# A change to a kernel

A Trainium2 kernel in raw Bass. Each change is traced through the code before it is run; then its result is given, and at the end why.

## The inputs

The reference program's inputs, by name, type and shape:

~~~text
x: float32 [6250, 512]
src: int32 [100000]
dst: int32 [100000]
L0_gnn_t_emb: float32 [256]
L0_gnn_W: float32 [512, 512]
L0_gnn_b: float32 [512]
L0_gnn_Wt: float32 [256, 512]
L0_gnn_bt: float32 [512]
L1_gnn_Wl1: float32 [512, 512]
L1_gnn_Wr1: float32 [512, 512]
L1_gnn_b1: float32 [512]
L1_gnn_Wl2: float32 [512, 512]
L1_gnn_Wr2: float32 [512, 512]
L1_gnn_b2: float32 [512]
~~~

## The kernel

This version passes the check below. Parts that the changes do not touch are left out, as marked.

~~~python
import concourse.bass as bass
from concourse import mybir
from contextlib import ExitStack
def gnn_resnorm(nc, x, src, dst, t_emb, w0, b0, wt, bt, wl1t, wr1t, b1, wl2t, wr2t, b2, out):
    fp32, bf16 = mybir.dt.float32, mybir.dt.bfloat16
    i32, i16 = mybir.dt.int32, mybir.dt.int16
    ALU, ACT = mybir.AluOpType, mybir.ActivationFunctionType
    N, D = x.shape
    E = src.shape[0]
    P = 128
    T = -(-N // P)
    TAIL = N - (T - 1) * P
# ... lines 13 to 18 left out
    assert WT + 1 <= WIN_BITS
    CH = 2
    GROUP = CH * P
    SLOTS = 8
    HR = 4
    FRONT = SLOTS * GROUP
    REAL = -(-(FRONT + E) // GROUP)
    NBLK = -(-REAL // SLOTS)
    NG = NBLK * SLOTS
    assert NBLK % 2 == 0
    STEP = 2 * FRONT
    NC = NG * CH
    QC = 8
    CQ = NC // QC
    NW = NG // HR
    assert NW < P
    SB = -(-NG // P)
    PR = 1
    SUMS = 2
    HID = 2
    LAG = 3
    FIN_AT, DEV_AT, NORM_AT = 3, 4, 6
    NL = 3
    EC = -(-E // P)
    CAP = 23
    NODE = 4
    DW = P // NODE
    KEYS = NODE * T
    CB = 4
    TX = T + 1
    WX = 2 * TX
    PAD = 20000
    MOST = FRONT + CAP * EC
    B0MAX = 2 * (MOST // STEP)
    CCOLS = -(-MOST // P) + CB
    CTILES = T + 3
    BATCH_BITS = 2 ** 11 - 1
    BLOCK_BITS = 255
    assert NL * NBLK <= BLOCK_BITS
    assert DW * (-(-CCOLS // CB) + 1) <= BATCH_BITS
    XL = 2 + -(-(T - 2) // 8)
    SORT_GAP, LOADS_GAP = 3600, 7600
    ROUNDS_PER_HALF, ROUNDS_PER_END = 4 / 3, 0.64
    assert MOST < 2 ** 15 and NW + 1 < P
    COUNT_BLOCKS = DW // 2
    BATCHES, AHEAD = 4, 2
    assert BATCHES == 2 * AHEAD
    DENSE_BLOCKS = -(-T // 2)
    OWN0 = 2 * DENSE_BLOCKS
    assert COUNT_BLOCKS + DENSE_BLOCKS + B0MAX < NBLK and OWN0 + 1 < CTILES
    GMAX = DW * (-(-CCOLS // CB) + 1)
    TWOS = [(t, min(2, T // 7 - t % (T // 7))) for t in range(T) if t % (T // 7) % 2 == 0]
    PAIRS = len(TWOS) // 7
    DVE_PAIRS = 2
    assert len(TWOS) == 7 * PAIRS
    HB = 34
    EPAD = NG * GROUP
    NB, BT = 7, T // 7
    assert EC % HB == 0 and NB * BT == T and EC // HB % 2 == 1
    assert CQ * QC == NC and CQ <= P and EPAD > FRONT + P * EC
    ctx = ExitStack()
    with ctx:
        def sb(name, shape, dt, scope=ctx):
            return scope.enter_context(nc.sbuf_tensor(name, shape, dt))
        def pb(name, shape, dt):
            return ctx.enter_context(nc.psum_tensor(name, shape, dt))
        def sem(name):
            return ctx.enter_context(nc.semaphore(name))
        src_rows = nc.dram_tensor("src_rows", [NG, GROUP], i32, kind="Internal").ap()
        dst_rows = nc.dram_tensor("dst_rows", [NG, GROUP], i32, kind="Internal").ap()
        table0 = nc.dram_tensor("table0", [T * P, D], fp32, kind="Internal").ap()
        rows32 = [nc.dram_tensor(f"rows32_{n}", [T * P, D], fp32, kind="Internal").ap() for n in range(1, NL)]
        tables = [table0] + rows32
        X = sb("X", [P, T, D], fp32)
        idx_tab = sb("idx_tab", [P, (NBLK + 2) * SLOTS * CH], i16)
        dst_tab = sb("dst_tab", [P, NC], i16)
        dst_end = sb("dst_end", [P, 2 * CH], fp32)
        win_base = sb("win_base", [P, WT + 2], fp32)
        ended = sb("ended", [1, 1 + NG], i32)
        halves = sb("halves", [1, 2 + NW], i32)
        end_at = sb("end_at", [1, WT + 1], i32)
        dst_rel = sb("dst_rel", [P, (NBLK + 1) * SLOTS * CH], bf16)
        rooted = sb("rooted", [1, 2 + NW], i32)
        b_all = sb("b_all", [P, D], fp32)
        ones = sb("ones", [P, P], fp32)
# ... lines 104 to 142 left out
        assert 4 * NC <= 4 * SLOTS * CH * H
# ... lines 144 to 160 left out
        rooted_w = sb("rooted_w", [P, 2], fp32, mid)
        rooted_f = sb("rooted_f", [P, 2], fp32, mid)
# ... lines 163 to 188 left out
        before = sb("before", [P, P], fp32, sort)
# ... lines 190 to 214 left out
        hbuf = sb("hbuf", [P, HID, D], fp32)
# ... lines 216 to 218 left out
        aggT_ps = pb("aggT_ps", [P, D], fp32)
# ... lines 220 to 227 left out
        names = """edges_copied pad_made dst_loaded x_loaded consts_made oh_ready oh_used hist_done deg_made
# ... lines 229 to 232 left out
            mean_ready squares_made rstd_ready norm_ready x_stored h_stored h_ready x_reloaded idx_copied
# ... lines 234 to 236 left out
        S = {n: sem(n) for n in names}
# ... lines 238 to 258 left out
        def each_block(eng, b0, L, part, step=1):
# ... lines 260 to 282 left out
        def hidden(t1):
            return hbuf[:, :, :].rearrange("p b d -> p (b d)")[:, bass.ds((t1 % HID) * D, D)]
# ... lines 285 to 292 left out
        def rooted_before(which, b):
            return nc.values_load_multi_w_load_instructions(
                rooted[0:1, bass.ds(b * (SLOTS // HR), SLOTS // HR + 1)], engines=[which], min_val=0, max_val=T,
# ... lines 296 to 320 left out
        def _(sp):
# ... lines 322 to 378 left out
            load_weights(0, w0, "wl_loaded")
            def store_x(t):
                t1 = nc.s_assert_within(t + 1, 1, T, skip_runtime_bounds_check_because="a tile of the graph")
                sp.wait_ge(S["norm_ready"], t1)
                sp.dma_start(rows32[0][rows_of(t1), :], tile_of_x(t1)).then_inc(S["x_stored"], 16)
            with sp.Fori(0, T // 2) as t:
                store_x(t)
            sp.wait_ge(S["c_taken"], DW + 2)
            load_weights(1, wr1t, "wr_loaded")
            with sp.Fori(T // 2, T) as t:
                store_x(t)
            load_weights(0, wl1t, "wl_loaded")
            sp.wait_ge(S["x_stored"], 16 * T)
            with sp.Fori(0, T) as t:
                t1 = nc.s_assert_within(t + 1, 1, T, skip_runtime_bounds_check_because="a tile of the graph")
                sp.wait_ge(S["h_ready"], t1)
                sp.wait_ge(S["h_stored"], t1 * 16 + 16 * (HID + LAG - 1))
                sp.dma_start(rows32[1][rows_of(t1), :], hidden(t1)).then_inc(S["h_stored"], 16)
                sp.dma_start(tile_of_x(t1), rows32[0][rows_of(t1), :]).then_inc(S["x_reloaded"], 16)
            load_weights(0, wl2t, "wl_loaded")
            with sp.Fori(0, T - 2) as t:
                t1 = nc.s_assert_within(t + 1, 1, T - 2, skip_runtime_bounds_check_because="the full tiles after the first")
                sp.wait_ge(S["norm_ready"], t1 + T)
                sp.dma_start(out[bass.ds(t1 * P, P), :], tile_of_x(t1)).then_inc(S["out_stored"], 16)
            sp.wait_ge(S["norm_ready"], 2 * T - 1)
            sp.dma_start(out[(T - 1) * P:N, :], X[0:TAIL, T - 2, :]).then_inc(S["out_stored"], 16)
            sp.wait_ge(S["norm_ready"], 2 * T)
            sp.dma_start(out[0:P, :], X[:, T - 1, :]).then_inc(S["out_stored"], 16)
            sp.wait_ge(S["out_stored"], 16 * T)
        @block.gpsimd
        def _(pool):
            nc.gpsimd.memset(hpad[0:1, :], PAD).then_inc(S["pad_made"], 1)
            nc.gpsimd.memset(X[:, T - 2, :], 0.0).then_inc(S["x_tail_zero"], 1)
            nc.gpsimd.memset(lifted[:, :], float(T * P))
            nc.gpsimd.iota(iota_lo[:, :, :], [[1, P], [0, HB]], base=0, channel_multiplier=0,
                           allow_small_or_imprecise_dtypes=True)
            nc.gpsimd.memset(zeros[:, :], 0.0)
            nc.gpsimd.memset(ones[:, :], 1.0)
            nc.gpsimd.memset(ended[0:1, 0:1], 0)
            nc.gpsimd.memset(halves[0:1, 0:1], 0)
            nc.gpsimd.memset(rooted[0:1, 0:1], 0)
            nc.gpsimd.memset(counts[:, T:CTILES, :], 0)
            nc.gpsimd.iota(iota_key[:, :], [[1, KEYS]], base=0, channel_multiplier=0,
                           allow_small_or_imprecise_dtypes=True)
            nc.gpsimd.iota(win_base[:, 0:WT + 1], [[H, WT + 1]], base=0, channel_multiplier=0,
                           allow_small_or_imprecise_dtypes=True)
            nc.gpsimd.memset(win_base[:, WT + 1:WT + 2], float(H))
            nc.gpsimd.memset(eps[:, :], EPS)
            nc.gpsimd.memset(ident[:, :], 0.0)
            nc.gpsimd.iota(iota_row[:, :], [[1, P]], base=0, channel_multiplier=0,
                           allow_small_or_imprecise_dtypes=True).then_inc(S["consts_made"], 1)
            pool.wait_ge(S["consts_made"], 1)
            nc.gpsimd.affine_select(out=lifted[:, :], in_=lifted[:, :], compare_op=ALU.is_ge, fill=0.0, base=-CAP,
                                    pattern=[[0, 1]], channel_multiplier=1)
            nc.gpsimd.affine_select(out=ident[:, :], in_=ident[:, :], compare_op=ALU.not_equal, fill=1.0, base=0,
                                    pattern=[[-1, P]], channel_multiplier=1).then_inc(S["consts_made"], 1)
            pool.wait_ge(S["hist_done"], 1)
            nc.gpsimd.iota(key_base[:, :], [[KEYS, DW + 1]], base=-P * T, channel_multiplier=0,
                           allow_small_or_imprecise_dtypes=True)
            nc.gpsimd.iota(iota_w[:, :], [[1, WX]], base=0, channel_multiplier=0,
                           allow_small_or_imprecise_dtypes=True)
            nc.gpsimd.affine_select(out=node_mask[:, :], in_=ones[:, 0:DW + 1], compare_op=ALU.is_gt, fill=0.0, base=0,
                                    pattern=[[NODE, DW + 1]], channel_multiplier=-1)
            nc.gpsimd.iota(iota_s[:, :], [[P, SB]], base=0, channel_multiplier=1,
                           allow_small_or_imprecise_dtypes=True).then_inc(S["consts_made"], 1)
            pool.wait_ge(S["order_known"], 1)
            with pool.If(pool.value_load(unsorted[0:1, 0:1], min_val=0, max_val=EPAD) > 0):
                pool.wait_ge(S["edges_copied"], 8 * 16)
                nc.gpsimd.affine_select(out=before[:, :], in_=ones[:, :], compare_op=ALU.is_gt, fill=0.0, base=0,
                                        pattern=[[1, P]], channel_multiplier=-1)
                nc.gpsimd.affine_select(out=not_before[:, :], in_=ones[:, :], compare_op=ALU.is_ge, fill=0.0, base=0,
                                        pattern=[[-1, P]], channel_multiplier=1).then_inc(S["sort_consts"], 1)
                last_edge = pool.to_reg(FRONT + E - 1)
                with pool.Fori(0, EC) as c:
                    pool.wait_ge(S["sort_placed"], c + 1)
                    for k, rows in enumerate((src_rows, dst_rows)):
                        pool.sem_inc(S["sort_taken"], 1)
                        nc.gpsimd.indirect_dma_start(
                            out=rows.rearrange("g (e a) -> (g e) a", a=1),
                            out_offset=bass.IndirectOffsetOnAxis(ap=place_i[:, 0:1], axis=0),
                            in_=edge_val[:, k:k + 1], in_offset=None,
# ... lines 460 to 466 left out
            for L in range(NL):
                if L == 0:
                    table_stored(pool)
                elif L == 1:
                    pool.wait_ge(S["x_stored"], 16 * T)
                else:
                    pool.wait_ge(S["h_stored"], 16 * (T + HID + LAG))
# ... lines 474 to 489 left out
        def _(dve):
            v = nc.vector
            count = [0]
            def link(ins):
                count[0] += 1
                ins.then_inc(S["chain"], 1)
                dve.wait_ge(S["chain"], count[0])
            dve.sem_inc(S["prod_read"], PR + LAG)
            dve.sem_inc(S["agg_ready"], 1)
            dve.sem_inc(S["root_added"], 1 + LAG)
            dve.sem_inc(S["x_biased"], LAG)
            dve.sem_inc(S["mean_ready"], LAG)
            dve.sem_inc(S["rstd_ready"], LAG)
            dve.wait_ge(S["dst_loaded"], 16 * 8)
            dve.wait_ge(S["consts_made"], 2)
            link(v.tensor_scalar(late_ext[:, :], dst_nat[:, :], float(P), lifted[:, 0:1], ALU.is_lt, ALU.mult))
# ... lines 506 to 514 left out
            v.tensor_copy(unsorted[0:1, 0:1], aggT_ps[0:1, 0:1]).then_inc(S["order_known"], 1)
# ... lines 516 to 536 left out
            def group_starts():
# ... lines 538 to 541 left out
                link(v.tensor_tensor_scan(end_w[:, :], ones[:, 0:WX], n_of, 0.0, ALU.mult, ALU.add))
                link(v.tensor_scalar(grp_f[:, 0, :], end_w[:, :], float(FRONT), None, ALU.add))
# ... lines 544 to 547 left out
                v.tensor_scalar(start_blk[:, :], first_i[0:1, 1:2], 2.0, None, ALU.mult).then_inc(S["start_made"], 1)
                v.tensor_scalar(first_f[:, 0:1], first_i[:, 1:2], float(2 * SLOTS), None, ALU.mult)
                link(v.tensor_scalar(first_f[:, 1:2], first_i[:, 1:2], float(2 * SLOTS // HR), None, ALU.mult))
                dve.wait_ge(S["consts_made"], 3)
            def sort_edges():
                dve.wait_ge(S["order_known"], 1)
                with dve.If(dve.value_load(unsorted[0:1, 0:1], min_val=0, max_val=EPAD) > 0):
                    dve.wait_ge(S["sort_loaded"], 32)
                    dve.wait_ge(S["sort_consts"], 1)
                    v.tensor_scalar(sort_tile_i[:, :], sort_dst[:, :], float(P), lifted[:, 0:1], ALU.is_lt,
                                    ALU.mult).then_inc(S["sort_made"], 1)
# ... lines 559 to 566 left out
                    v.tensor_scalar(sort_skip[:, :], sort_tile[:, :], float(WX), float(2 * EPAD), ALU.is_ge,
                                    ALU.mult).then_inc(S["sort_done"], 1)
                    dve.wait_ge(S["sort_done"], 1)
                    with dve.Fori(0, EC) as c:
                        col = bass.ds(c, 1)
                        v.tensor_scalar(sort_oh[:, :], iota_w[:, :], sort_tile[:, col], None,
                                        ALU.is_equal).then_inc(S["sort_oh_made"], 1)
                        v.tensor_copy(edge_val[:, 0:1], sort_src[:, col])
                        v.tensor_copy(edge_val[:, 1:2], sort_dst[:, col])
                        dve.wait_ge(S["sort_ranked"], c + 1)
                        v.tensor_tensor(sort_at[:, 0, :], aggT_ps[:, 0:WX], grp_f[:, 0, :],
                                        ALU.add).then_inc(S["sort_read"], 1)
                        dve.wait_ge(S["sort_read"], c * 3 + 1)
                        v.scalar_tensor_tensor(sort_at[:, 1, :], sort_at[:, 0, :], 1.0, sort_oh[:, :], ALU.mult, ALU.mult,
                                               accum_out=place[:, :]).then_inc(S["sort_read"], 1)
                        dve.wait_ge(S["sort_read"], c * 3 + 2)
                        v.tensor_tensor(place_i[:, :], place[:, :], sort_skip[:, col],
                                        ALU.add).then_inc(S["sort_read"], 1)
                        dve.wait_ge(S["sort_read"], c * 3 + 3)
                        dve.sem_inc(S["sort_placed"], 1)
                        dve.wait_ge(S["sort_counted"], c + 1)
                        dve.wait_ge(S["sort_scattered"], (c + 1) * 32)
                    dve.sem_inc(S["sort_done"], 1)
                dve.nop()
            def row_numbers():
                dve.wait_ge(S["rows_loaded"], 32)
                v.tensor_scalar(drow_f[0:CQ, :, :], drow_nat[0:CQ, :, :], float(-P), None, ALU.add)
                v.tensor_scalar(src_f[0:CQ, :, :], src_nat[0:CQ, :, :], 0.0, float(N - 1), ALU.max,
                                ALU.min).then_inc(S["rows_cast"], 1)
            def ends_and_rounds():
                link(v.tensor_copy(grp_i[:, :], grp_f[:, 1, 2:WX]))
                link(v.tensor_scalar(grp_s[:, :], grp_i[:, :], 8, None, ALU.arith_shift_right))
                v.tensor_scalar(half_last[:, :], iota_s[:, 0:1], float(HR), float(HR - 1), ALU.mult, ALU.add)
                link(v.tensor_tensor(rooted_f[:, 0:1], iota_s[:, 0:1], first_f[:, 1:2], ALU.subtract))
                v.tensor_scalar(rooted_f[:, 1:2], rooted_f[:, 0:1], 0.0, float(T), ALU.is_ge, ALU.mult)
                link(v.tensor_scalar(end_g[:, :], grp_s[:, :], first_f[:, 0:1], float(REAL - 1), ALU.max, ALU.min))
                v.tensor_copy(end_at[0:1, 0:WT], end_g[0:1, :])
                v.tensor_copy(end_at[0:1, WT:WT + 1], end_g[0:1, 0:1])
                for q in range(SB):
                    v.tensor_scalar(pick[:, q, :], end_g[:, :], iota_s[:, q:q + 1], 0.0, ALU.is_le,
                                    ALU.add, accum_out=ended_s[:, q:q + 1])
                v.tensor_scalar(pick[:, SB, :], end_g[:, :], half_last[:, :], 0.0, ALU.is_le, ALU.add,
                                accum_out=ended_h[:, :])
                link(v.tensor_scalar(pick[:, SB + 1, 0:T], end_g[:, :].rearrange("p (t h) -> p t h", h=2)[:, :, 1],
                                     half_last[:, :], 0.0, ALU.is_le, ALU.add, accum_out=ended_t[:, :]))
                link(v.tensor_scalar(rooted_w[:, 0:1], rooted_f[:, 0:1], ROUNDS_PER_HALF, 1.0 + ROUNDS_PER_HALF,
                                     ALU.mult, ALU.add))
                link(v.scalar_tensor_tensor(rooted_w[:, 0:1], ended_h[:, :], -ROUNDS_PER_END, rooted_w[:, 0:1], ALU.mult, ALU.add))
                link(v.tensor_scalar(rooted_i[:, :], rooted_w[:, 0:1], 0.0, float(T), ALU.max, ALU.min))
                link(v.tensor_copy(rooted_w[:, 1:2], rooted_i[:, :]))
                link(v.tensor_tensor(rooted_w[:, 0:1], ended_t[:, :], rooted_w[:, 1:2], ALU.max))
                v.tensor_tensor(rooted_w[:, 0:1], rooted_w[:, 0:1], rooted_f[:, 1:2], ALU.min).then_inc(S["ended_made"], 1)
            def biases():
                dve.wait_ge(S["bias_ps"], 1)
                dve.wait_ge(S["consts_made"], 2)
                v.tensor_copy(bin_row[0:1, :], selfT_ps[0:1, :]).then_inc(S["b0_made"], 1)
            def tile_end_counts():
                dve.wait_ge(S["ended_ps"], 1)
                v.tensor_copy(ended[0:1, 1:1 + NG], hist_ps[0:1, 0:NG])
                v.tensor_tensor_scan(rooted[0:1, 1:2 + NW], ones[0:1, 0:1 + NW], aggT_ps[0:1, 0:1 + NW], 0.0, ALU.mult, ALU.max)
                v.tensor_copy(halves[0:1, 1:2 + NW], aggT_ps[0:1, P:P + 1 + NW])
                v.tensor_copy(ended_f[0:1, :], hist_ps[0:1, 0:SB * P]).then_inc(S["ended_copied"], 1)
            def column_numbers():
                dve.wait_ge(S["tabs_made"], 2)
                link(v.tensor_copy(iota_ps[:, 0:H], iota_row[:, 0:H]))
            def relative_targets():
                dve.wait_ge(S["tabs_made"], 2)
                dve.wait_ge(S["base_ps"], 1)
                link(v.tensor_copy(dst_tab[:, :], dst_f[:, :]))
                link(v.scalar_tensor_tensor(
                    dst_f[:, CH:NC].rearrange("p (g j) -> p g j", j=CH),
                    hist_ps[:, 0:NG - 1].unsqueeze(2).to_broadcast([P, NG - 1, CH]), -float(H),
                    dst_f[:, CH:NC].rearrange("p (g j) -> p g j", j=CH), ALU.mult, ALU.add))
                v.tensor_scalar(dst_rel[:, 0:NC], dst_f[:, :], -1.0, float(H), ALU.max,
                                ALU.min).then_inc(S["rel_made"], 1)
                dve.wait_ge(S["rel_made"], 1)
            def ranges():
                dve.wait_ge(S["ranges_ps"], 1)
                whole = dense_f[0:1, 0, :]
                pos = dense_f[0:1, 1, :]
                link(v.tensor_scalar(whole[:, 0:1], unsorted[0:1, 0:1], 1.0, None, ALU.min))
                link(v.tensor_scalar(whole[:, 1:2], whole[:, 0:1], -1.0, 1.0, ALU.mult, ALU.add))
                link(v.tensor_scalar(pos[:, :], dense_rng_ps[0:1, 0:DW + 1], whole[:, 1:2], None, ALU.mult))
                v.tensor_scalar(whole[:, 2:3], end_w[0:1, 1:2], whole[:, 0:1], None, ALU.mult)
                link(v.tensor_scalar(dense_i[:, 0, :], pos[:, :], float(FRONT), None, ALU.add))
                link(v.tensor_scalar(dense_f[0:1, 2, :], pos[:, :], whole[:, 2:3], float(FRONT + P - 1), ALU.add, ALU.add))
                v.tensor_copy(dense_i[:, 1, :], dense_f[0:1, 2, :])
                link(v.tensor_scalar(dense_i[:, 2, :], dense_i[:, 0, :], 7, None, ALU.arith_shift_right))
                link(v.tensor_scalar(dense_i[:, 3, :], dense_i[:, 1, :], 7, None, ALU.arith_shift_right))
                link(v.tensor_tensor(dense_i[:, 1, 0:DW], dense_i[:, 3, 1:DW + 1], dense_i[:, 2, 0:DW], ALU.subtract))
                link(v.tensor_scalar(dense_i[:, 0, 0:DW], dense_i[:, 1, 0:DW], CB - 1, None, ALU.add))
                link(v.tensor_scalar(dense_i[:, 1, 0:DW], dense_i[:, 0, 0:DW], 2, None, ALU.arith_shift_right))
                link(v.tensor_copy(dense_f[0:1, 3, 0:DW], dense_i[:, 1, 0:DW]))
                v.memset(dense_f[0:1, 4, 0:1], 0.0)
                link(v.tensor_tensor_scan(dense_f[0:1, 4, 1:DW + 1], ones[0:1, 0:DW], dense_f[0:1, 3, 0:DW], 0.0, ALU.mult,
                                          ALU.add))
                v.tensor_copy(dense_first[:, :], dense_f[0:1, 4, :])
                pairs = dense_seq[:, :].rearrange("a (w k) -> a w k", k=2)
                v.tensor_copy(pairs[:, :, 0], dense_f[0:1, 4, :])
                v.tensor_copy(dense_f[0:1, 6, DW:DW + 1], dense_f[0:1, 4, DW:DW + 1])
                link(v.scalar_tensor_tensor(dense_f[0:1, 6, 0:DW], dense_f[0:1, 4, 0:DW], float(AHEAD),
# ... lines 668 to 670 left out
                v.scalar_tensor_tensor(dense_shift[:, :], dense_f[0:1, 4, :], float(-CB), dense_f[0:1, 5, :], ALU.mult,
# ... lines 672 to 674 left out
            for first, many in TWOS[0:DVE_PAIRS]:
                t = first + 1
                v.tensor_scalar(stage[:, 0, t, :], X[:, t, :], dinv[:, t:t + 1], None, ALU.mult).then_inc(S["staged_dve"], 1)
# ... lines 678 to 690 left out
            def dense_columns():
# ... lines 692 to 694 left out
                link(v.scalar_tensor_tensor(key[:, :], dst_tab[:, 0:CCOLS], float(T), key[:, :], ALU.mult, ALU.add))
# ... lines 696 to 721 left out
            def own_rows(L, r):
                if L == 1:
                    dve.wait_ge(S["root_ready"], r + (T * (L - 1) + 1))
                    v.tensor_tensor(tile_of_x(r), root_ps[:, :], b_all[:, :],
                                    ALU.add).then_inc(S["root_added"], 1)
                else:
                    v.tensor_tensor(tile_of_x(r), b_all[:, :], tile_of_x(r),
                                    ALU.add).then_inc(S["b2_added"], 1)
                    dve.wait_ge(S["b2_added"], r)
                    dve.wait_ge(S["root_ready"], r + (T * (L - 1) + 1))
                    v.tensor_tensor(tile_of_x(r), root_ps[:, :], tile_of_x(r),
                                    ALU.add).then_inc(S["root_added"], 1)
            def finish(L, t1):
                if L > 0:
                    dve.wait_ge(S["root_added"], t1 + (T * (L - 1) + 1 + LAG))
                else:
                    dve.wait_ge(S["x_biased"], t1 + LAG)
                dve.wait_ge(S["prod_ready"], t1 + (T * L + LAG))
                scale = column((dinv, rcnt, rcnt)[L], t1)
                if L == 1:
                    v.scalar_tensor_tensor(tile_of_x(t1), product(L, t1), scale, tile_of_x(t1), ALU.mult,
                                           ALU.add).then_inc(S["prod_read"], 1)
                    return
                v.scalar_tensor_tensor(tile_of_x(t1), product(L, t1), scale, tile_of_x(t1), ALU.mult, ALU.add,
                                       accum_out=column(sums, t1)).then_inc(S["prod_read"], 1)
                dve.wait_ge(S["prod_read"], t1 + (T * L + PR + LAG))
                v.tensor_scalar(column(sums, t1), column(sums, t1), -1.0 / D, None,
                                ALU.mult).then_inc(S["mean_ready"], 1)
# ... lines 750 to 765 left out
            def own_part(t1):
                dve.wait_ge(S["agg_ready"], t1 * 2 + 1)
                v.scalar_tensor_tensor(agg[:, :], tile_of_x(t1), column(dinv, t1), agg[:, :], ALU.mult,
# ... lines 769 to 771 left out
            def norm(L, t1):
                ends = L // 2 * T
                dve.wait_ge(S["root_taken"], t1 + (ends + LAG))
                v.reciprocal(column(root, t1), column(root, t1)).then_inc(S["rstd_ready"], 1)
                dve.wait_ge(S["rstd_ready"], t1 + (ends + LAG))
                v.tensor_scalar(tile_of_x(t1), tile_of_x(t1), column(sums, t1), column(root, t1), ALU.add,
                                ALU.mult).then_inc(S["norm_ready"], 1)
# ... lines 779 to 788 left out
            for L in range(NL):
# ... lines 790 to 795 left out
                        add_halves(L, w1, 0)
                    with dve.Else():
                        targets_of_end(L, w1, w1 + 1, w1 + 1)
                        add_halves(L, w1, 1)
                        if L == 0:
                            own_part(tile_at(w1, 0))
                        if L != 1:
                            with dve.If(w1 > NORM_AT):
                                norm(L, tile_at(w1, NORM_AT))
                            dve.nop()
                    dve.nop()
                def half_block(which, cols, read, times):
                    dve.wait_ge(read, times)
                    v.tensor_tensor(
                        oh[:, which * HR:(which + 1) * HR, :, :].rearrange("p n j e -> p (n j) e"),
                        iota_ps[:, 0:H].unsqueeze(1).to_broadcast([P, HR * CH, H]),
                        dst_rel[:, cols].unsqueeze(2).to_broadcast([P, HR * CH, H]),
                        ALU.is_equal).then_inc(S["oh_made"], 1)
                def groups(i, b):
                    ends = halves_before(mybir.EngineType.DVE, b)
                    if L > 0:
                        rounds = rooted_before(mybir.EngineType.DVE, b)
                    for half in range(2):
                        if L > 0:
                            each(dve, rounds[half], rounds[half + 1], lambda r: own_rows(L, r), T)
                        else:
                            with dve.If(i < COUNT_BLOCKS):
                                count_edges(nc.s_assert_within(i, 0, COUNT_BLOCKS - 1,
                                                               skip_runtime_bounds_check_because="asked just here"), half)
                            dve.nop()
                        half_block(1 - half, bass.ds(b * (SLOTS * CH) + (half + 1) * HR * CH, HR * CH),
                                   slot_read[(SLOTS - 1, HR - 1)[half]], i + free_again((SLOTS - 1, HR - 1)[half], L, half))
                        each(dve, ends[half], ends[half + 1], window_end)
                if L == 0:
                    targets_of_end(0, 0, 1, 1)
                    half_block(0, bass.ds(b0 * (SLOTS * CH), HR * CH), slot_read[HR - 1], free_again(HR - 1, L, 0))
                    dve.wait_ge(S["b0_all_ps"], 1)
                    table_stored(dve)
                    dense_columns()
                    first_batches()
                if L == 1:
                    dve.wait_ge(S["x_stored"], 16 * T)
                elif L == 2:
                    dve.wait_ge(S["x_reloaded"], 16 * T)
                if L > 0:
                    dve.wait_ge(S["b_loaded"], 16 * L)
                each_block(dve, b0, L, groups)
                if L == 1:
                    finish(L, T - 1)
                    finish(L, T)
                else:
                    norm(L, T - 2)
                    finish(L, T - 1)
                    norm(L, T - 1)
                    finish(L, T)
                    norm(L, T)
        @block.scalar
        def _(act):
            a = nc.scalar
            act.sem_inc(S["h_stored"], 16 * (HID + LAG))
            act.sem_inc(S["aggT_ready"], LAG)
            act.sem_inc(S["c_taken"], 2)
            act.sem_inc(S["squares_made"], LAG)
            act.sem_inc(S["root_taken"], LAG)
            load_columns(act, dst_next, 1)
            act.wait_ge(S["consts_made"], 1)
            a.activation(sqsum[:, 0:1], eps[:, 0:1], ACT.Sqrt)
            act.wait_ge(S["deg_made"], 1)
            a.activation(dinv[:, :], dinv[:, :], ACT.Sqrt).then_inc(S["deg_made"], 1)
            act.wait_ge(S["deg_made"], 3)
            act.wait_ge(S["x_loaded"], 16 * XL)
            def edge_tables():
                act.wait_ge(S["src_ps"], 1)
                a.activation(idx_tab[:, 0:4 * CQ], tmp_ps[0][:, 0:4 * CQ], ACT.Copy)
                a.activation(idx_tab[:, 4 * CQ:NC], tmp_ps[1][:, 0:NC - 4 * CQ], ACT.Copy).then_inc(S["tabs_made"], 1)
                act.wait_ge(S["dst_ps"], 1)
                a.activation(dst_f[:, 0:4 * CQ], tmp_ps[2][:, 0:4 * CQ], ACT.Copy)
                a.activation(dst_f[:, 4 * CQ:NC], tmp_ps[3][:, 0:NC - 4 * CQ], ACT.Copy).then_inc(S["tabs_made"], 1)
            for n, (first, many) in enumerate(TWOS):
                b = first // BT
                if b >= 2:
                    act.wait_ge(stage_stored[stage_part(first)], 16 * (b // 2))
                for t in range(first, first + (1 if n < DVE_PAIRS else many)):
                    a.activation(stage[:, b % 2, t % BT, :], X[:, t, :], ACT.Copy,
                                 scale=dinv[:, t:t + 1]).then_inc(S["staged_act"], 1)
# ... lines 881 to 913 left out
            def take_transposed(L, t1):
                act.wait_ge(S["aggT_done"], t1 + (T * L + 1))
                a.activation(aggT[:, :], aggT_ps[:, :], ACT.Copy).then_inc(S["aggT_ready"], 1)
            def take_own(L):
                act.wait_ge(S["selfT_done"], (T + 1) * (L - 1) + 1)
                a.activation(selfT[:, :], selfT_ps[:, :], ACT.Copy).then_inc(S["selfT_ready"], 1)
                next_counts(2)
            def window_end(L, w1):
                with act.If((w1 & 1) > 0):
                    take_sum(L, w1, 0)
                    with act.If(w1 > 1):
                        take_transposed(L, tile_ended(w1))
                    act.nop()
                with act.Else():
                    take_sum(L, w1, 1)
                    with act.If(w1 > DEV_AT):
                        (deviation, rectify, deviation)[L](L, tile_at(w1, DEV_AT))
                    act.nop()
                act.nop()
            def take_sum(L, w1, bank):
                act.wait_ge(S["sum_ready"], w1 + WT * L)
                act.wait_ge(S["agg_ready"], w1 + WT * L)
                a.activation(half_sum[:, :], sum_ps[H:P, bank * D:(bank + 1) * D],
                             ACT.Copy).then_inc(S["half_taken"], 1)
            def own_rows(L, r):
                act.wait_ge(S["selfT_done"], r + ((T + 1) * (L - 1) + 1))
                a.activation(selfT[:, :], selfT_ps[:, :], ACT.Copy).then_inc(S["selfT_ready"], 1)
                act.dma_start(selfbuf[:, :], rows32[L - 1][rows_of(r + 2), :]).then_inc(S["self_loaded"], 16)
                next_counts(nc.s_assert_within(r + 2, 1, CTILES, skip_runtime_bounds_check_because="two tiles ahead"))
            def deviation(L, t1):
                ends = L // 2 * T
                junk = selfT[:, :] if L == 0 else hbuf[:, 0, :]
                act.wait_ge(S["mean_ready"], t1 + (ends + LAG))
                a.activation(junk, tile_of_x(t1), ACT.Square, bias=column(sums, t1),
                             accum_out=column(sqsum, t1)).then_inc(S["squares_made"], 1)
                act.wait_ge(S["squares_made"], t1 + (ends + LAG))
                a.activation(column(root, t1), column(sqsum, t1), ACT.Sqrt, scale=1.0 / D,
                             bias=eps[:, 0:1]).then_inc(S["root_taken"], 1)
            def rectify(L, t1):
                act.wait_ge(S["prod_read"], t1 + (T * L + PR + LAG))
                act.wait_ge(S["h_stored"], t1 * 16 + 16 * LAG)
                a.activation(hidden(t1), tile_of_x(t1), ACT.Relu).then_inc(S["h_ready"], 1)
            for L in range(NL):
                if L == 1:
                    act.wait_ge(S["x_stored"], 16 * T)
                elif L == 2:
                    act.wait_ge(S["h_stored"], 16 * (T + HID + LAG))
                if L > 0:
                    act.dma_start(selfbuf[:, :], rows32[L - 1][2 * P:3 * P, :]).then_inc(S["self_loaded"], 16)
                def counts_of_half(i, half):
                    def taken(i):
                        take_counts(i * 2 + half, (root_ps, dense_ps)[half])
                        if half == 1:
                            with act.If(i > COUNT_BLOCKS - 2):
                                first_counts()
                            act.nop()
                    def ahead(d):
                        if half == 0:
                            tile_ahead(d * 2 + 1)
                        else:
                            with act.If(d < DENSE_BLOCKS - 1):
                                tile_ahead(d * 2 + 2)
                            act.nop()
                    early_blocks(act, i, taken, ahead)
                def groups(i, b):
                    ends = halves_before(mybir.EngineType.Activation, b)
                    if L > 0:
                        rounds = rooted_before(mybir.EngineType.Activation, b)
                    for half in range(2):
                        if L > 0:
                            each(act, rounds[half], rounds[half + 1], lambda r: own_rows(L, r), T)
                        else:
                            counts_of_half(i, half)
                        each(act, ends[half], ends[half + 1], lambda w1: window_end(L, w1))
                    act.wait_ge(slot_full[SLOTS - 1], i * (16 * CH) + 16 * CH)
                    next_indices(i & 1, b + 2)
                each_block(act, b0, L, groups)
                take_transposed(L, T)
                if L == 1:
                    act.wait_ge(S["root_ready"], T + 1)
                    act.dma_start(W[1][:, :, :], wr2t.rearrange("(k p) d -> p k d", p=P)).then_inc(S["wr_loaded"], 16)
                    act.wait_ge(S["root_added"], T + 1 + LAG)
                    act.dma_start(b_all[:, :], b2.rearrange("(a d) -> a d", a=1).to_broadcast([P, D])
                                  ).then_inc(S["b_loaded"], 16)
                    act.wait_ge(S["h_stored"], 16 * (1 + HID + LAG))
                    act.wait_ge(S["self_loaded"], 16 * own_loads(2))
                    act.dma_start(selfbuf[:, :], rows32[1][P:2 * P, :]).then_inc(S["self_loaded"], 16)
                    next_counts(1)
# ... lines 1002 to 1013 left out
        def _(pe):
# ... lines 1015 to 1025 left out
            pe.sem_inc(S["prod_ready"], LAG)
            pe.wait_ge(S["consts_made"], 2)
            pe.wait_ge(S["order_read"], 1)
            mm(aggT_ps[0:1, 0:1], fall_sum[:, :], ones[:, 0:1], start=True, stop=True).then_inc(S["order_ps"], 1)
# ... lines 1030 to 1043 left out
            for h in range(2):
                total = mm(tmp_ps[h][:, 0:TX], ones[h * H:(h + 1) * H, :], cnt[h * H:(h + 1) * H, :], start=True, stop=True)
# ... lines 1046 to 1049 left out
            with pe.If(pe.value_load(unsorted[0:1, 0:1], min_val=0, max_val=EPAD) > 0):
                clear(aggT_ps, WX)
                with pe.Fori(0, EC) as c:
                    pe.wait_ge(S["sort_oh_made"], c + 1)
                    mm(aggT_ps[:, 0:WX], before[:, :], sort_oh[:, :], start=False, stop=True,
                       skip_group_check=True).then_inc(S["sort_ranked"], 1)
                    pe.wait_ge(S["sort_read"], c * 3 + 1)
                    mm(aggT_ps[:, 0:WX], not_before[:, :], sort_oh[:, :], start=False, stop=True,
# ... lines 1058 to 1068 left out
            nc.tensor.transpose(aggT_ps[0:1, P:2 * P], ended_h[:, :], ident[:, :])
            nc.tensor.transpose(aggT_ps[0:1, 0:P], rooted_w[:, 0:1], ident[:, :]).then_inc(S["ended_ps"], 1)
            pe.wait_ge(S["ended_copied"], 1)
            mm(hist_ps[:, 0:SB * P], ones[0:1, :], ended_f[0:1, :], start=True, stop=True).then_inc(S["base_ps"], 1)
# ... lines 1073 to 1075 left out
            mm(selfT_ps[0:2, :], ones[0:2, 0:2], bin_row[0:2, :], start=False, stop=True).then_inc(S["bias_ps"], 1)
            pe.wait_ge(S["b0_made"], 1)
            mm(selfT_ps[:, :], ones[0:1, :], bin_row[0:1, :], start=True, stop=True).then_inc(S["b0_all_ps"], 1)
# ... lines 1079 to 1115 left out
            def transpose_sum(L, t1, sums):
# ... lines 1117 to 1119 left out
                for k in range(KD):
                    last = nc.tensor.transpose(aggT_ps[:, k * P:(k + 1) * P], agg[:, k * P:(k + 1) * P], ident[:, :])
                last.then_inc(S["aggT_done"], 1)
            def weigh(L, t1):
                pe.wait_ge(S["wl_loaded"], 16 * (L + 1))
                pe.wait_ge(S["prod_read"], t1 + (T * L + LAG))
                pe.wait_ge(S["aggT_ready"], t1 + (T * L + LAG))
# ... lines 1127 to 1139 left out
            def own_rows(L, r):
                pe.wait_ge(S["root_added"], r + (T * (L - 1) + LAG))
                pe.wait_ge(S["selfT_ready"], r + (T + 1) * (L - 1))
                by_weights(root_ps, selfT, 1).then_inc(S["root_ready"], 1)
                pe.wait_ge(S["self_loaded"], (r + (own_loads(L) + L - 1)) * 16)
                pe.wait_ge(S["cbuf_ready"], r + (counts_read(L) + 1))
                add_dense(selfbuf[:, :], False)
                transpose_own(selfbuf)
# ... lines 1148 to 1170 left out
            for L in range(NL):
                if L == 0:
                    pe.wait_ge(S["b0_made"], 1)
                else:
                    pe.wait_ge(S["wr_loaded"], 16 * L)
                    pe.wait_ge(S["cbuf_ready"], counts_read(L) + 1)
                    if L == 1:
                        pe.wait_ge(S["x_biased"], T + LAG)
# ... lines 1179 to 1182 left out
                        pe.wait_ge(S["self_loaded"], (own_loads(2) + 1) * 16)
                        add_dense(selfbuf[:, :], True)
                        transpose_own(selfbuf)
                def first_layer_half(i, half):
                    def count(i):
                        first = nc.values_load_multi_w_load_instructions(
                            dense_first[0:1, bass.ds(i * 2 + half, 2)], engines=[mybir.EngineType.PE], min_val=0, max_val=GMAX,
                            skip_runtime_bounds_check_because="counts of batches, bounded by the capped number of edges")[1]
                        count_window(i * 2 + half, (root_ps, dense_ps)[half], first[0], first[1])
                    early_blocks(pe, i, count, lambda d: first_layer_dense(d, half))
                def groups(i, b):
                    ends = ended_before(mybir.EngineType.PE, b * SLOTS, SLOTS)
                    if L > 0:
                        rounds = rooted_before(mybir.EngineType.PE, b)
                    for n in range(SLOTS):
                        def own_work():
                            if L > 0:
                                each(pe, rounds[n // HR], rounds[n // HR + 1], lambda r: own_rows(L, r), T)
                            else:
                                first_layer_half(i, n // HR)
                        group(i, n, ends[n], ends[n + 1], own_work)
                def group(i, n, first, end, own_work):
                    if n % HR == 0:
                        pe.wait_ge(S["oh_made"], i * (SLOTS // HR) + (n // HR + 1))
                    pe.wait_ge(slot_full[n], i * (16 * CH) + 16 * CH)
                    with pe.If((first & 1) > 0):
                        add_chunk(oh[:, n, :, :], n, 0, D, False).then_inc(slot_read[(n - 1) % SLOTS], 1)
                        add_chunk(oh[:, n, :, :], n, 1, D, False)
                    with pe.Else():
                        add_chunk(oh[:, n, :, :], n, 0, 0, False).then_inc(slot_read[(n - 1) % SLOTS], 1)
                        add_chunk(oh[:, n, :, :], n, 1, 0, False)
                    pe.nop()
                    if n % HR == 0:
                        own_work()
                    with pe.If(end > first):
                        with pe.Fori(first & WIN_BITS, end) as w:
                            window_end(L, n, nc.s_assert_within(
                                w + 1, 1, WT, skip_runtime_bounds_check_because="a window of the graph"))
                    pe.nop()
                each_block(pe, b0, L, groups)
                after_sums(0).then_inc(slot_read[SLOTS - 1], 1)
                transpose_sum(L, T, WT * (L + 1) + 1)
                weigh(L, T)
_INS = ['x', 'src', 'dst', 'L0_gnn_t_emb', 'L0_gnn_W', 'L0_gnn_b', 'L0_gnn_Wt', 'L0_gnn_bt', 'L1_gnn_Wl1', 'L1_gnn_Wr1',
        'L1_gnn_b1', 'L1_gnn_Wl2', 'L1_gnn_Wr2', 'L1_gnn_b2']
_TRANSPOSED = ('L1_gnn_Wl1', 'L1_gnn_Wr1', 'L1_gnn_Wl2', 'L1_gnn_Wr2')
def build(nc, arrays):
    args = [nc.dram_tensor(f"in_{n}", arrays[f"in_{n}"].shape, mybir.dt.from_np(arrays[f"in_{n}"].dtype),
                           kind="ExternalInput").ap() for n in _INS]
    out = nc.dram_tensor("out_0", arrays["in_x"].shape, mybir.dt.float32, kind="ExternalOutput").ap()
    gnn_resnorm(nc, *args, out)
def kernel(**inputs):
    import numpy as np
    import concourse.bacc as bacc
    from concourse.bass_utils import run_bass_kernel_spmd
    nc = bacc.Bacc("TRN2", target_bir_lowering=False, num_devices=1)
    arrays = {}
    for n in _INS:
        w = np.asarray(inputs[n])
        arrays[f"in_{n}"] = np.ascontiguousarray(w.T if n in _TRANSPOSED else w)
    build(nc, arrays)
    return run_bass_kernel_spmd(nc, [arrays], core_ids=[0]).results[0]["out_0"]
~~~

## The check

Each version is built for the chip and then run in the instruction-level simulator with its race detector on. The run must end, and the outputs must be finite and agree with the reference within bounds. A version can fail by a data race, a semaphore race, a deadlock, NaN or inf, wrong values, a read of memory that it has not written, or a refusal by the build. The simulator fills memory that was never written with NaN and refuses most reads of bytes that still belong to an earlier tile. The race detector takes semaphore waits and drains, with what follows from them, as order. Queue order serves between TensorE's matmuls and transposes, except in the row-tile case below; on another engine it does not order a compute instruction's write after an earlier compute instruction's read, whatever the distance. It also counts as data races, when nothing orders them, two engines on one PSUM bank and 32-partition quadrant, reads included; two matmuls from different row tiles of one tiling mode into one bank and quadrant; and two Pool instructions in which different Q7 cores both read or both write the same 16 partitions, the cores being counted from each operand's start partition. A wait on an engine's compute instruction covers its earlier compute instructions. Most reads of SBUF or PSUM bytes last written under another tensor's name are refused, padding included.

## Change 1, to the kernel above

~~~diff
--- before.py
+++ after.py
@@ -59,6 +59,9 @@
     XL = 2 + -(-(T - 2) // 8)
     SORT_GAP, LOADS_GAP = 3600, 7600
     ROUNDS_PER_HALF, ROUNDS_PER_END = 4 / 3, 0.64
+    BEFORE = 2
+    FIRST_TILES = T - 2
+    assert 16 * FIRST_TILES > 15 * T + BEFORE + 3
     assert MOST < 2 ** 15 and NW + 1 < P
     COUNT_BLOCKS = DW // 2
     BATCHES, AHEAD = 4, 2
@@ -416,7 +419,7 @@
             nc.gpsimd.memset(ones[:, :], 1.0)
             nc.gpsimd.memset(ended[0:1, 0:1], 0)
             nc.gpsimd.memset(halves[0:1, 0:1], 0)
-            nc.gpsimd.memset(rooted[0:1, 0:1], 0)
+            nc.gpsimd.memset(rooted[0:1, 0:1], BEFORE)
             nc.gpsimd.memset(counts[:, T:CTILES, :], 0)
             nc.gpsimd.iota(iota_key[:, :], [[1, KEYS]], base=0, channel_multiplier=0,
                            allow_small_or_imprecise_dtypes=True)
@@ -623,7 +626,8 @@
             def tile_end_counts():
                 dve.wait_ge(S["ended_ps"], 1)
                 v.tensor_copy(ended[0:1, 1:1 + NG], hist_ps[0:1, 0:NG])
-                v.tensor_tensor_scan(rooted[0:1, 1:2 + NW], ones[0:1, 0:1 + NW], aggT_ps[0:1, 0:1 + NW], 0.0, ALU.mult, ALU.max)
+                v.tensor_tensor_scan(rooted[0:1, 1:2 + NW], ones[0:1, 0:1 + NW], aggT_ps[0:1, 0:1 + NW], float(BEFORE), ALU.mult,
+                                     ALU.max)
                 v.tensor_copy(halves[0:1, 1:2 + NW], aggT_ps[0:1, P:P + 1 + NW])
                 v.tensor_copy(ended_f[0:1, :], hist_ps[0:1, 0:SB * P]).then_inc(S["ended_copied"], 1)
             def column_numbers():
@@ -833,12 +837,13 @@
                     table_stored(dve)
                     dense_columns()
                     first_batches()
-                if L == 1:
-                    dve.wait_ge(S["x_stored"], 16 * T)
-                elif L == 2:
-                    dve.wait_ge(S["x_reloaded"], 16 * T)
                 if L > 0:
+                    written = S[("x_stored", "x_reloaded")[L - 1]]
                     dve.wait_ge(S["b_loaded"], 16 * L)
+                    dve.wait_ge(written, 16 * FIRST_TILES)
+                    for r in range(BEFORE):
+                        own_rows(L, r + 1)
+                    dve.wait_ge(written, 16 * T)
                 each_block(dve, b0, L, groups)
                 if L == 1:
                     finish(L, T - 1)
@@ -954,12 +959,13 @@
                 act.wait_ge(S["h_stored"], t1 * 16 + 16 * LAG)
                 a.activation(hidden(t1), tile_of_x(t1), ACT.Relu).then_inc(S["h_ready"], 1)
             for L in range(NL):
-                if L == 1:
-                    act.wait_ge(S["x_stored"], 16 * T)
-                elif L == 2:
-                    act.wait_ge(S["h_stored"], 16 * (T + HID + LAG))
                 if L > 0:
+                    stored, before = ((S["x_stored"], 0), (S["h_stored"], 16 * (HID + LAG)))[L - 1]
+                    act.wait_ge(stored, before + 16 * FIRST_TILES)
                     act.dma_start(selfbuf[:, :], rows32[L - 1][2 * P:3 * P, :]).then_inc(S["self_loaded"], 16)
+                    for r in range(BEFORE):
+                        own_rows(L, r + 1)
+                    act.wait_ge(stored, before + 16 * T)
                 def counts_of_half(i, half):
                     def taken(i):
                         take_counts(i * 2 + half, (root_ps, dense_ps)[half])
@@ -1219,6 +1225,9 @@
                             window_end(L, n, nc.s_assert_within(
                                 w + 1, 1, WT, skip_runtime_bounds_check_because="a window of the graph"))
                     pe.nop()
+                if L > 0:
+                    for r in range(BEFORE):
+                        own_rows(L, r + 1)
                 each_block(pe, b0, L, groups)
                 after_sums(0).then_inc(slot_read[SLOTS - 1], 1)
                 transpose_sum(L, T, WT * (L + 1) + 1)
~~~

### Trace

1. The hunks, in diff order.
- Constants: `BEFORE = 2`, `FIRST_TILES = T - 2`, and an assert `16 * FIRST_TILES > 15 * T + BEFORE + 3`.
- Pool: `rooted[0:1, 0:1]` is set to 2 instead of 0.
- DVE `tile_end_counts`: the scan into `rooted` starts at 2.0.
- DVE per layer: the wait on `x_stored` or `x_reloaded` for 16*T is split. A wait for 16*(T-2) comes first, then `own_rows(L, 1)` and `own_rows(L, 2)`, then 16*T.
- ACT per layer: the same split on `x_stored` or `h_stored`, with the `selfbuf` load and two rounds of `own_rows` between.
- PE: two rounds of `own_rows` before `each_block`.

2. Do the loops skip or repeat rounds? `rooted` index 0 is 2. The scan computes max(1 * state, data) from 2.0, so every entry is at least 2. Halves before the first real block have `rooted_f[:,1:2]` = 0 through the `is_ge` against 0, and the following `min` makes their data 0. The scan gives 2 there. With b0 = 0, the first entry read is `rooted[0]` = 2. With b0 > 0 it is a half before the first one, again 2. The block loops therefore begin after two rounds. The body of `each` is left out, but the old start of 0 meant round 1 first, so a start of 2 means round 3. Late entries still reach T. Memset to an int32 cell and an immediate scan seed are legal, and 2 lies within min_val 0 and max_val T.

3. Can the three engines deadlock over the early rounds? At L=1, r=1, DVE waits `root_ready` >= 2. PE waits `root_added` >= 1 + LAG, which the prefill `1 + LAG` supplies, and `selfT_ready` >= 1. ACT `take_own` or an earlier line supplies that one (its call is left out, but r=1 was also the first round before the change). PE then signals `root_ready`, and waits for `self_loaded` and `cbuf_ready`. ACT issued its `selfbuf` load before its rounds. At r=2 PE waits `root_added` >= 2 + LAG, which DVE supplies after round 1. ACT r=1 waits `selfT_done`, signalled by PE `transpose_own`. The three run in step, in the old round order, with no window work between.

4. Do the new DVE waits hang? `x_stored` comes from SP's stores, which need `norm_ready` up to T, all issued by DVE in layer 0. SP's interposed wait `c_taken` >= DW + 2 was on the path before too. At L=2, `x_reloaded` depends on `h_ready` from ACT `rectify` for all T; `finish(1, T)` precedes the wait. `b_loaded` >= 32 is issued by ACT after `root_added` >= T + 1 + LAG, met by layer 1. No cycle appears.

5. `h_stored` on ACT at L=2: the wait is 80 + 16*(T-2). SP waits `t1 * 16 + 16 * (HID + LAG - 1)` before each store. For t1 = 1 that is 80, the prefill. For t1 = 2 it is 96, which is the whole of store 1. At most one store is in flight, so 80 + 16*(T-2) means exactly stores 1 to T-2. The loads of rows 2, 3 and 4 follow. This wait is unambiguous.

6. `x_stored` at L=1: how many stores can be in flight? `store_x(t)` waits only for `norm_ready` >= t1, then issues with +16 on completion. Nothing waits for `x_stored` between issues; the first such wait on SP is `sp.wait_ge(S["x_stored"], 16 * T)` after both loops. All increments of stores t1 = 1..T are therefore unordered among themselves by any semaphore. DVE has already issued norm(0, T) when it reaches its wait, so stores T-1 and T may be in flight along with older ones. The threshold 16*(T-2) can be reached by stores 1..T-2, or partly by increments of T-1 and T while an older store still lacks some.

7. Does the assert close it? The Trainium skill's DMA page says each engine's +1 is a strongly ordered write, landing only after that engine's earlier writes. If some engine has not finished store j, it has posted at most j-1, and the other 15 at most T each, giving 15*T + j - 1. With 16*(T-2) > 15*T + 5, stores 1 to 5 must be complete. Accesses before the full wait touch x tiles 1 and 2 on DVE and stored rows 2, 3 and 4 on ACT, all within five. The data are sound on the chip, provided each store uses all 16 engines, as 128 partitions do.

8. Does that argument count as order for the check? It fixes the bytes needed, but not which increments meet the wait. The same page warns that completion is not FIFO per issuing engine and that two DMAs in flight sharing a semaphore can satisfy an intermediate wait by different increments. The check names precisely a wait that different increments can meet. Taken per DMA, leaving out store 1 still leaves 16*(T-1) >= 16*(T-2), so the wait does not prove store 1 complete. A following DVE write of `tile_of_x(1)` would then need another order after store 1's read of it.

9. `x_reloaded` at L=2: the reload `sp.dma_start(tile_of_x(t1), rows32[0]...)` is issued each trip, and the next trip waits for `h_stored` and `h_ready`, never for `x_reloaded`. Two reloads can be in flight, so the wait for 16*(T-2) has the same form. It comes later than the L=1 case.

10. PSUM in the early rounds: DVE reads `root_ps` after `root_ready`, and PE rewrites it after `root_added`. At L=1 layer 0's use of `root_ps` for counts is taken by ACT before its layer ends, and PE already waits `cbuf_ready` and `x_biased`. `selfT` as junk in `deviation(0)` is ACT's own write, and ACT waits for `x_stored` >= 16*(T-2), which cannot cover the last deviations by itself. The next `selfT` write is by ACT again, behind its own wait on `squares_made` in `deviation`, and `selfT_ready` covers both. No fault is established here.

11. Weighing: bounds, rounds and deadlock look sound, and the `h_stored` split is serialized. The weak place is the intermediate wait on `x_stored`, met first on ACT or DVE entering layer 1, with up to T unordered DMA increments behind it. The per-engine counting argument saves the data, but a detector that treats a DMA's increments per instruction should report the wait itself as a semaphore race. A detector that follows each engine's ordered increments would let it pass. The forecast is a semaphore race, with a real chance of a pass.

Verdict before the run: it fails with a semaphore race (chance of passing: 38 in 100).

### Result

The version failed with a semaphore race.

~~~text
SemaphoreRace: DVE (I-2063) waits for semaphore $148 x_stored >= 752, which can be met by SP (I-221) (incremented it to 16), SP (I-221) (incremented it to 32), SP (I-221) (incremented it to 48), SP (I-221) (incremented it to 64), SP (I-221) (incremented it to 80), SP (I-221) (incremented it to 96), SP (I-221) (incremented it to 112), SP (I-221) (incremented it to 128), SP (I-221) (incremented it to 144), SP (I-221) (incremented it to 160), SP (I-221) (incremented it to 176), SP (I-221) (incremented it to 192), SP (I-221) (incremented it to 208), SP (I-221) (incremented it to 224), SP (I-221) (incremented it to 240), SP (I-221) (incremented it to 256), SP (I-221) (incremented it to 272), SP (I-221) (incremented it to 288), SP (I-221) (incremented it to 304), SP (I-221) (incremented it to 320), SP (I-221) (incremented it to 336), SP (I-221) (incremented it to 352), SP (I-221) (incremented 
~~~

## Trying a fix

Steps 8 and 9 found this. The cut message's DVE wait for `x_stored` >= 752 is 16 * 47; SP's stores share that count. Tiles T - 1 and T must issue after the first T - 2 complete. ACT's `x_stored` wait and DVE's `x_reloaded` wait need the same order.

~~~diff
--- before.py
+++ after.py
@@ -389,9 +389,12 @@
             sp.wait_ge(S["c_taken"], DW + 2)
             load_weights(1, wr1t, "wr_loaded")
-            with sp.Fori(T // 2, T) as t:
+            with sp.Fori(T // 2, FIRST_TILES) as t:
+                store_x(t)
+            sp.wait_ge(S["x_stored"], 16 * FIRST_TILES)
+            with sp.Fori(FIRST_TILES, T) as t:
                 store_x(t)
             load_weights(0, wl1t, "wl_loaded")
             sp.wait_ge(S["x_stored"], 16 * T)
-            with sp.Fori(0, T) as t:
+            def store_h(t):
                 t1 = nc.s_assert_within(t + 1, 1, T, skip_runtime_bounds_check_because="a tile of the graph")
                 sp.wait_ge(S["h_ready"], t1)
@@ -399,4 +402,9 @@
                 sp.dma_start(rows32[1][rows_of(t1), :], hidden(t1)).then_inc(S["h_stored"], 16)
                 sp.dma_start(tile_of_x(t1), rows32[0][rows_of(t1), :]).then_inc(S["x_reloaded"], 16)
+            with sp.Fori(0, FIRST_TILES) as t:
+                store_h(t)
+            sp.wait_ge(S["x_reloaded"], 16 * FIRST_TILES)
+            with sp.Fori(FIRST_TILES, T) as t:
+                store_h(t)
             load_weights(0, wl2t, "wl_loaded")
             with sp.Fori(0, T - 2) as t:
~~~

Each intermediate wait now counts exactly the first T - 2 transfers, since SP issues the last two only after the same count. The added waits need only transfers already issued, so no cycle appears, and the totals stay 16 * T. `h_stored` was already serialized. The remaining risk is a second fault hidden by the first, in the early rounds' use of `selfbuf`, `selfT` or PSUM, where left-out lines matter; it looks smaller than the chance of a pass. Chance of passing: 77 in 100.

The patched version passed the check.

The run confirms that holding back the last two transfers closes the reported race with the early rounds kept (not run on a chip). The patch cures the fault for the check. It gives up the overlap of the last two stores, and of the last two reloads, with earlier ones. The `x_reloaded` hunk was not tested alone. "Tiles T - 1 and T must issue after" is too strong: a separate semaphore for those two would also do.

## Why change 1 failed

A wait for at least a count is safe from an increment that it did not count if that increment is ordered after the wait, or after the increments that the wait counted. Here the stores were ordered among themselves by no semaphore, so the increments of stores T - 1 and T were ordered after neither. Before the change the full total, 16 * T, left no increment over.

On the chip the wait is probably harmless (not run). The Trainium skill's DMA page says each engine's +1 is strongly ordered behind its earlier writes. With T = 49, the per-engine bound proves stores 1 to 17 done, while the early rounds touch only tiles 1 to 4. The same count serves the reloads at L = 2. This rests on 16 engines per 128-partition transfer. The page still advises one semaphore per in-flight slot, and the checker does not credit the per-engine count.

On a chip. Only the checker objects to this; by the code and the pages no harm to the result on a chip follows (not run).

The trace in hindsight. Step 8 decided it, and step 6 supplied the unordered stores. One sentence of step 8 is not borne out: the check lists a semaphore race but does not define it, so it does not name "precisely a wait that different increments can meet". Steps 5, 6 and 9 hold; step 7's count holds as well, and its "stores 1 to 5" is on the safe side of the 17 that the value proves. The result settles the doubt left in step 11: the detector does not follow per-engine increments in judging this wait. Step 9's wait on `x_reloaded` was not reached in the failing run; the patched version orders the reloads there too. The pass also bears out step 11's view that bounds, rounds and deadlock were sound. Steps 2 and 3 leaned on left-out lines, the body of `each` and the call of `take_own`.

To carry over. When a wait on a semaphore shared by several DMAs in flight is lowered below their full total, check that every increment left uncounted is ordered after the wait or after the increments that it counts. An arithmetic bound over engines may protect the data, yet this race detector still refuses the wait. Issuing the later DMAs only after the counted ones have completed makes the lower value sound.
